# A change to a kernel

A Trainium2 kernel in Tile for eight cores. Each change is traced through the code before it is run; then its result is given, and at the end why.

## The reference

~~~python
import numpy as np
import jax
import jax.numpy as jnp
def _softmax(x, axis=-1):
    return jax.nn.softmax(x, axis=axis)
def _gelu(x):
    return jax.nn.gelu(x, approximate=True)
def _silu(x):
    return jax.nn.silu(x)
def _sigmoid(x):
    return jax.nn.sigmoid(x)
def _layernorm(x, axis=-1, eps=1e-05):
    m = jnp.mean(x, axis=axis, keepdims=True)
    v = jnp.var(x, axis=axis, keepdims=True)
    return (x - m) / jnp.sqrt(v + eps)
def _scatter_add(tgt, idx, src, axis=0):
    return tgt.at[idx].add(src)
def _segment_sum(src, seg, n):
    return jax.ops.segment_sum(src, seg, n)
kernel_name = 'mk_adj_preln_d2_adj_r2_bf4812'
def setup_float32(seed: int=0):
    np.random.seed(seed)
    _w = jnp.asarray
    def _rec_inputs():
        import jax
        import jax.numpy as jnp
        _gk = jax.random.key(0)
        x = -0.0005207 + 1.001 * jax.random.normal(jax.random.fold_in(_gk, 1), (8192, 128), jnp.float32)
        _a = jax.random.bernoulli(jax.random.fold_in(_gk, 2), 0.00195312, (8192, 8192))
        _a = jnp.logical_or(_a, jnp.swapaxes(_a, -1, -2))
        _a = jnp.logical_or(_a, jnp.eye(8192, dtype=bool))
        _af = _a.astype(jnp.float32)
        _af = _af * jax.random.uniform(jax.random.fold_in(_gk, 3), (8192, 8192), jnp.float32, 0.05, 1)
        adj = _af
        return (x, adj)
    x, adj = _rec_inputs()
    def _L0_gnn_setup():
        import jax, jax.numpy as jnp
        import numpy as np
        ALPHA = 0.1
        N, F = (8192, 128)
        key = jax.random.key(0)
        k1, k2, k3 = jax.random.split(key, 3)
        x = jax.random.normal(k1, (N, F), dtype=jnp.float32)
        adj = jax.random.uniform(k2, (N, N), dtype=jnp.float32)
        h = jax.random.normal(k3, (N, F), dtype=jnp.float32)
        return {'x': x, 'adj': adj, 'h': h}
    _L0_gnn_all = _L0_gnn_setup()
    _L0_gnn_in = {k: v for k, v in _L0_gnn_all.items() if k in ('h',)}
    del _L0_gnn_all
    def _L1_gnn_setup():
        import jax, jax.numpy as jnp
        import numpy as np
        N, DIM = (8192, 128)
        def _gru_cell(x, h, W_ih, W_hh, b_ih, b_hh):
            gi = x @ W_ih.T + b_ih
            gh = h @ W_hh.T + b_hh
            i_r, i_z, i_n = jnp.split(gi, 3, axis=-1)
            h_r, h_z, h_n = jnp.split(gh, 3, axis=-1)
            r = jax.nn.sigmoid(i_r + h_r)
            z = jax.nn.sigmoid(i_z + h_z)
            n = jnp.tanh(i_n + r * h_n)
            return (1.0 - z) * n + z * h
        key = jax.random.key(0)
        ks = jax.random.split(key, 8)
        states = jax.random.normal(ks[0], (N, DIM), dtype=jnp.float32)
        adj = jax.random.uniform(ks[1], (N, N), dtype=jnp.float32)
        s = 1.0 / np.sqrt(DIM)
        W_msg = jax.random.uniform(ks[2], (DIM, DIM), minval=-s, maxval=s, dtype=jnp.float32)
        b_msg = jax.random.uniform(ks[3], (DIM,), minval=-s, maxval=s, dtype=jnp.float32)
        W_ih = jax.random.uniform(ks[4], (3 * DIM, DIM), minval=-s, maxval=s, dtype=jnp.float32)
        W_hh = jax.random.uniform(ks[5], (3 * DIM, DIM), minval=-s, maxval=s, dtype=jnp.float32)
        b_ih = jax.random.uniform(ks[6], (3 * DIM,), minval=-s, maxval=s, dtype=jnp.float32)
        b_hh = jax.random.uniform(ks[7], (3 * DIM,), minval=-s, maxval=s, dtype=jnp.float32)
        return {'states': states, 'adj': adj, 'W_msg': W_msg, 'b_msg': b_msg, 'W_ih': W_ih, 'W_hh': W_hh, 'b_ih': b_ih, 'b_hh': b_hh}
    _L1_gnn_all = _L1_gnn_setup()
    _L1_gnn_in = {k: v for k, v in _L1_gnn_all.items() if k in ('W_msg', 'b_msg', 'W_ih', 'W_hh', 'b_ih', 'b_hh')}
    del _L1_gnn_all
    return {'x': x, 'adj': adj, 'L0_gnn_h': _L0_gnn_in['h'], 'L1_gnn_W_msg': _L1_gnn_in['W_msg'], 'L1_gnn_b_msg': _L1_gnn_in['b_msg'], 'L1_gnn_W_ih': _L1_gnn_in['W_ih'], 'L1_gnn_W_hh': _L1_gnn_in['W_hh'], 'L1_gnn_b_ih': _L1_gnn_in['b_ih'], 'L1_gnn_b_hh': _L1_gnn_in['b_hh']}
def reference_float32(x, adj, L0_gnn_h, L1_gnn_W_msg, L1_gnn_b_msg, L1_gnn_W_ih, L1_gnn_W_hh, L1_gnn_b_ih, L1_gnn_b_hh):
    import jax
    import jax.numpy as jnp
    def _L0_gnn_ref(x, adj, h):
        import jax, jax.numpy as jnp
        import numpy as np
        ALPHA = 0.1
        N, F = (8192, 128)
        return (1.0 - ALPHA) * (adj @ x) + ALPHA * h
    def _L1_gnn_ref(states, adj, W_msg, b_msg, W_ih, W_hh, b_ih, b_hh):
        import jax, jax.numpy as jnp
        import numpy as np
        N, DIM = (8192, 128)
        def _gru_cell(x, h, W_ih, W_hh, b_ih, b_hh):
            gi = x @ W_ih.T + b_ih
            gh = h @ W_hh.T + b_hh
            i_r, i_z, i_n = jnp.split(gi, 3, axis=-1)
            h_r, h_z, h_n = jnp.split(gh, 3, axis=-1)
            r = jax.nn.sigmoid(i_r + h_r)
            z = jax.nn.sigmoid(i_z + h_z)
            n = jnp.tanh(i_n + r * h_n)
            return (1.0 - z) * n + z * h
        agg = adj @ states
        msg = jax.nn.relu(agg @ W_msg.T + b_msg)
        return _gru_cell(msg, states, W_ih, W_hh, b_ih, b_hh)
    h = jnp.maximum(_layernorm(x, axis=-1), 0.0)
    x = x + _L0_gnn_ref(h, adj, L0_gnn_h)
    h = jnp.maximum(_layernorm(x, axis=-1), 0.0)
    x = x + _L1_gnn_ref(h, adj, L1_gnn_W_msg, L1_gnn_b_msg, L1_gnn_W_ih, L1_gnn_W_hh, L1_gnn_b_ih, L1_gnn_b_hh)
    return x
_drawn_inputs = setup_float32
def setup_float32(seed=0):
    import zlib
    import numpy as np
    out = dict(_drawn_inputs(seed))
    spreads = {}
    factors = {'L0_gnn_h': 3.516,
     'L1_gnn_b_msg': 55.502,
     'L1_gnn_W_hh': 3.674,
     'L1_gnn_b_ih': 22.98,
     'L1_gnn_b_hh': 30.311}
    for name, (base, spread) in spreads.items():
        noise = np.random.default_rng([zlib.crc32(name.encode()), seed]).standard_normal(out[name].shape)
        drawn = base * np.exp(spread * noise) if base else spread * noise
        out[name] = jnp.asarray(drawn.astype(out[name].dtype))
    for name, factor in factors.items():
        out[name] = (out[name] * factor).astype(out[name].dtype)
    return out
def setup_inputs():
    return {k: jnp.asarray(v).astype(jnp.bfloat16) for k, v in setup_float32(0).items()}
def reference(**inputs):
    out = reference_float32(**{k: v.astype(jnp.float32) for k, v in inputs.items()})
    return jax.tree.map(lambda v: v.astype(jnp.bfloat16), out)
~~~

## The kernel

This version passes the check below.

~~~python
from concourse import mybir
from concourse.replica_groups import get_cc_xor_peer_info
BF = mybir.dt.bfloat16
F32 = mybir.dt.float32
ACT = mybir.ActivationFunctionType
ALU = mybir.AluOpType
ENG = mybir.EngineType
CORES = ("core_a", "core_b", "hbm")
def input_shard_spec():
    return {"adj": (CORES, None), "x": (CORES, None), "L0_gnn_h": (CORES, None)}
def kernel(tc, ins, outs):
    nc = tc.nc
    adj, x, h = ins["adj"], ins["x"], ins["L0_gnn_h"]
    out = outs[0]
    def rows(ap):
        return ap.rearrange("(p t) f -> p (t f)", t=8)
    adj_v = adj.rearrange("(m b e) (R q k) -> b R e q m k", m=128, b=4, e=2, R=8, q=4)
    out_v = out.rearrange("(R p t) f -> p R (t f)", R=8, p=128, t=8)
    with (
        tc.sbuf_pool(name="big", bufs=1) as big,
        tc.sbuf_pool(name="land", bufs=7) as land,
        tc.sbuf_pool(name="const", bufs=1) as cp,
        tc.sbuf_pool(name="work", bufs=2) as wp,
        tc.sbuf_pool(name="gates", bufs=2) as gp,
        tc.psum_pool(name="psl1", bufs=1) as psl1,
        tc.psum_pool(name="psl0", bufs=2) as psl0,
        tc.psum_pool(name="psg", bufs=1) as psg,
        tc.psum_pool(name="pst", bufs=2) as pst,
    ):
        T = [big.tile([128, 32, 256], F32, name=f"T{b}") for b in range(4)]
        H0 = [big.tile([128, 8, 256], BF, name=f"H0_{k}") for k in range(4)]
        M1 = [big.tile([128, 8, 128], BF, name=f"M1_{t}") for t in range(8)]
        PIECES = [(0, slice(0, 128)), (1, slice(0, 128)), (2, slice(0, 128)), (3, slice(0, 96))]
        PIECES += [(3, slice(96, 128))]
        Y = [H0[b] for b in range(4)]
        xo = cp.tile([128, 8, 128], BF, name="xo")
        x_rows = rows(x)
        for k in range(2):
            nc.sync.dma_start(
                out=xo[:, 4 * k : 4 * k + 4, :].rearrange("p t f -> p (t f)"), in_=x_rows[:, 512 * k : 512 * k + 512]
            )
        ho = cp.tile([128, 8, 128], BF, name="ho")
        h0 = cp.tile([128, 8, 128], BF, name="h0")
        eps = cp.tile([128, 1], F32, name="eps")
        warm = cp.tile([128, 1], F32, name="warm")
        def stats(src, n, tag):
            st = wp.tile([128, n, 6], F32, name=f"st{tag}")
            mv = wp.tile([128, n, 2], F32, name=f"mv{tag}")
            for t in range(n):
                nc.vector.bn_stats(out=st[:, t, :], in_=src[:, t, :])
            for t in range(n):
                nc.vector.bn_aggr(out=mv[:, t, :], in_=st[:, t, :])
            return mv
        with (
            tc.collective(
                replica_groups=[list(range(8))], shared_outs=[t[:] for t in H0 + M1], sems=17
            ) as cc,
            tc.manual_schedule(engines={ENG.PE, ENG.DVE, ENG.Activation, ENG.Pool, ENG.SP}),
        ):
            def gather(k, dst, src):
                n = cc.remote_dma_broadcast_einops(dst, src, remote_sem=cc.sems[k], repeat="R p c -> S p R c")
                cc.wait_inc(cc.sems[k], n, acquire=[dst])
            def to_rank0(k, dst, ps, src):
                for arm in tc.SwitchCoreId([ENG.Pool]):
                    me = arm.logical % 8
                    masks = [
                        get_cc_xor_peer_info(arm.logical - me + r, r, node_id_4=arm.node_id_4).peer_dma_mask
                        for r in range(8)
                    ]
                    peer = get_cc_xor_peer_info(arm.logical, me, node_id_4=arm.node_id_4)
                    cc.remote_dma(
                        dst[ps, me, :], src, remote_sem=cc.sems[k], pid=peer.peer_pid,
                        routing_id=peer.peer_routing_id, dma_engine_mask=peer.peer_dma_mask,
                    )
                    if me == 0:
                        cc.wait_inc(cc.sems[k], sum(bin(m).count("1") for m in masks), acquire=[dst[ps]])
            def load(k):
                t, R = divmod(k, 8)
                b, e = divmod(t, 2)
                A = land.tile([128, 4, 256], BF, name="A")
                nc.sync.dma_start(out=A[:], in_=adj_v[b, R, e])
                nc.vector.transpose(
                    out=T[b][:, 4 * R : 4 * R + 4, 128 * e : 128 * e + 128].rearrange("p c (r s) -> p s c r", s=4),
                    in_=A[:].rearrange("p s k -> p (s k)").bitcast(F32).rearrange("p (s r c) -> p s c r", s=4, c=4),
                )
            nc.vector.memset(eps[:], 1e-5)
            nc.vector.memset(warm[:], 1.0)
            nc.scalar.activation(warm[:], warm[:], ACT.Sqrt)
            def ln0_stats(k):
                mv = stats(xo[:, 2 * k : 2 * k + 2, :], 2, f"a{k}")
                sd = wp.tile([128, 2], F32, name=f"sd{k}")
                nc.scalar.activation(sd[:], mv[:, :, 1], ACT.Sqrt, bias=eps[:])
                return mv, sd
            def ln0_apply(k, mv, sd):
                rs = wp.tile([128, 2], F32, name=f"rs{k}")
                nc.vector.reciprocal(out=rs[:], in_=sd[:])
                hk = h0[:, 2 * k : 2 * k + 2, :]
                if k % 2 == 0:
                    for t in range(2):
                        nc.vector.tensor_scalar(
                            out=hk[:, t, :], in0=xo[:, 2 * k + t, :], scalar1=mv[:, t, 0:1], scalar2=rs[:, t : t + 1],
                            op0=ALU.subtract, op1=ALU.mult,
                        )
                    nc.vector.tensor_scalar_max(out=hk, in0=hk, scalar1=0.0)
                else:
                    nn = wp.tile([128, 2], F32, name=f"nn{k}")
                    nc.vector.scalar_tensor_tensor(
                        out=nn[:], in0=mv[:, :, 0], scalar=-1.0, in1=rs[:], op0=ALU.mult, op1=ALU.mult
                    )
                    for t in range(2):
                        nc.scalar.activation(
                            hk[:, t, :], xo[:, 2 * k + t, :], ACT.Relu, bias=nn[:, t : t + 1], scale=rs[:, t : t + 1]
                        )
                gather(k, H0[k][:], hk.rearrange("p t f -> p (t f)"))
            s0, s1 = ln0_stats(0), ln0_stats(1)
            ln0_apply(0, *s0)
            s2 = ln0_stats(2)
            ln0_apply(1, *s1)
            s3 = ln0_stats(3)
            ln0_apply(2, *s2)
            ln0_apply(3, *s3)
            nc.scalar.activation(warm[:], warm[:], ACT.Sigmoid)
            wn = cp.tile([128, 8, 128], BF, name="wn")
            wt = cp.tile([128, 8, 128], BF, name="wt")
            bias = cp.tile([128, 4], F32, name="bias")
            idf = cp.tile([128, 128], F32, name="idf")
            idb = cp.tile([128, 128], BF, name="idb")
            nc.gpsimd.memset(idf[:], 0.0)
            nc.gpsimd.affine_select(
                out=idf[:], in_=idf[:], compare_op=ALU.not_equal, fill=1.0, base=0,
                pattern=[[-1, 128]], channel_multiplier=1,
            )
            nc.gpsimd.memset(wn[:, 7, :], 0.0)
            def side_loads(k):
                if k == 5:
                    nc.sync.dma_start(out=wn[:, 0, :], in_=ins["L1_gnn_W_msg"][:, :])
                if k in (8, 32):
                    lo = 512 * (k // 32)
                    nc.sync.dma_start(
                        out=ho[:].rearrange("p t f -> p (t f)")[:, lo : lo + 512], in_=rows(h)[:, lo : lo + 512]
                    )
                if k == 64:
                    for c in range(4):
                        for t, nm in ((1, "L1_gnn_W_ih"), (4, "L1_gnn_W_hh")):
                            nc.sync.dma_start(
                                out=wn[32 * c : 32 * c + 32, t : t + 3, :].rearrange("r t (a s) -> r (t a) s", s=32),
                                in_=ins[nm][:, 32 * c : 32 * c + 32].rearrange("(a r) s -> r a s", r=32),
                            )
                    nc.sync.dma_start(out=wn[0:3, 7, :], in_=ins["L1_gnn_b_ih"].rearrange("(o p) -> o p", o=3))
                    nc.sync.dma_start(out=wn[3:6, 7, :], in_=ins["L1_gnn_b_hh"].rearrange("(o p) -> o p", o=3))
                    nc.sync.dma_start(out=wn[6:7, 7, :], in_=ins["L1_gnn_b_msg"].rearrange("(o p) -> o p", o=1))
            wmT = wt[:, 0, :]
            wihT = [wt[:, 1 + i, :] for i in range(3)]
            whhT = [wt[:, 4 + i, :] for i in range(3)]
            bcol = cp.tile([128, 7], F32, name="bcol")
            b_r, b_z = bias[:, 0:1], bias[:, 1:2]
            b_in, b_hn, b_msg = bcol[:, 2:3], bcol[:, 5:6], bcol[:, 6:7]
            def weight_transposes(ts):
                for t in ts:
                    tp = pst.tile([128, 512], F32, name="tp")
                    tpb = tp[:].bitcast(BF)[:, 0:128]
                    nc.tensor.transpose(tpb, wn[:, t, :], idb[:])
                    if t < 7:
                        nc.scalar.copy(out=wt[:, t, :], in_=tpb)
                    else:
                        nc.scalar.copy(out=bcol[:], in_=tpb[:, 0:7])
                if 7 in ts:
                    nc.gpsimd.tensor_add(out=bias[:, 0:2], in0=bcol[:, 0:2], in1=bcol[:, 3:5])
            base = cp.tile([128, 8, 128], F32, name="base")
            x1 = base
            h1 = cp.tile([128, 8, 128], BF, name="h1")
            h1T = cp.tile([128, 8, 128], BF, name="h1T")
            acc1t = [psl1.tile([128, 512], F32, name=f"acc1_{b}") for b in range(2)]
            acc1 = [acc1t[b % 2][:, (b // 2) * 256 : (b // 2) * 256 + 256] for b in range(4)]
            def adjT(b, R, c, e):
                return T[b][:, 4 * R + c, :].bitcast(BF).rearrange("p (i e)->p i e", e=2)[:, :, e]
            def l0_mm(t, R, acc, js):
                b, e = divmod(t, 2)
                for j in js:
                    nc.tensor.matmul(
                        acc[:, 0:128], lhsT=adjT(b, R, j // 2, j % 2)[:, e * 128 : e * 128 + 128],
                        rhs=H0[j // 2][:, R, (j % 2) * 128 : (j % 2) * 128 + 128],
                        start=(R == 0 and j == 0), stop=(R == 7 and j == 7), skip_group_check=True,
                    )
            mhalf = cp.tile([128, 1], F32, name="mhalf")
            nc.gpsimd.memset(mhalf[:], -0.5)
            def post(t, acc):
                xt = x1[:, t, :]
                nc.vector.scalar_tensor_tensor(
                    out=xt, in0=acc[:, 0:128], scalar=0.9, in1=xt, op0=ALU.mult, op1=ALU.add
                )
                mv = stats(x1[:, t : t + 1, :], 1, "b")
                ve = wp.tile([128, 1], F32, name="ve")
                nc.vector.tensor_scalar_add(out=ve[:], in0=mv[:, 0, 1:2], scalar1=1e-5)
                rp = wp.tile([128, 1], F32, name="rp")
                nc.gpsimd.tensor_tensor(out=rp[:], in0=ve[:], in1=mhalf[:], op=ALU.pow)
                nm = wp.tile([128, 1], F32, name="nm")
                nc.vector.tensor_scalar_mul(out=nm[:], in0=mv[:, 0, 0:1], scalar1=-1.0)
                nn = wp.tile([128, 1], F32, name="nn")
                nc.gpsimd.tensor_mul(out=nn[:], in0=nm[:], in1=rp[:])
                nc.scalar.activation(h1[:, t, :], xt, ACT.Relu, bias=nn[:], scale=rp[:])
            def m_tr(t):
                tp = pst.tile([128, 512], F32, name="tp")
                tpb = tp[:].bitcast(BF)[:, 0:128]
                nc.tensor.transpose(tpb, h1[:, t, :], idb[:])
                nc.scalar.copy(out=h1T[:, t, :], in_=tpb)
            def m_mm(t):
                mp = pst.tile([128, 512], F32, name="tp")
                nc.tensor.matmul(mp[:, 0:128], lhsT=h1T[:, t, :], rhs=wmT, start=True, stop=True)
                m = wp.tile([128, 128], BF, name="m")
                nc.scalar.copy(out=m[:], in_=mp[:, 0:128])
                gather(4 + t, M1[t][:], m[:])
            opened = set()
            def l1_mm(t, b, es, half, ps=slice(0, 128), last=False):
                c, e = divmod(t, 2)
                o = acc1_v[b][:, es, ps]
                for R in range(4 * half, 4 * half + 4):
                    nc.tensor.matmul(
                        o, lhsT=M1[t][:, R, :], rhs=adjT(b, R, c, e).rearrange("k (e p) -> k e p", e=2)[:, es, ps],
                        start=(b % 2 not in opened), stop=(last and R == 4 * half + 3), skip_group_check=True,
                    )
                    opened.add(b % 2)
            BOTH = slice(0, 2)
            acc1_v = [acc1[b].rearrange("f (e p) -> f e p" if b < 3 else "f (p e) -> f e p", e=2) for b in range(4)]
            class Piece:
                def __init__(self, i):
                    self.i = i
                    self.b, self.ps = PIECES[i]
                    self.n = self.ps.stop - self.ps.start
                    self.hT = h1T[:, 2 * self.b : 2 * self.b + 2, self.ps]
                    self.zh, self.p1 = zhp[i % 2]
                def gate(self, nm, dt=F32):
                    return gp.tile([128, 2, 128], dt, name=nm)[:, :, self.ps]
                def last(self, half):
                    l1_mm(7, self.b, BOTH, half, self.ps, half == 1)
                def relu(self):
                    self.msg = wp.tile([128, 2, self.n], BF, name=f"msg{self.n}")
                    nc.scalar.activation(self.msg[:], acc1_v[self.b][:, :, self.ps], ACT.Relu, bias=b_msg)
                def pre(self):
                    pool, names = (psg, ("ga", "gb")) if self.i % 2 == 0 else (psl0, ("acc0", "acc0"))
                    ga, gb = [pool.tile([128, 512], F32, name=nm) for nm in names]
                    n = self.n
                    self.g = g = [
                        gt[:, o : o + 2 * n].rearrange("f (e p) -> f e p", e=2)
                        for gt, o in ((ga, 0), (ga, 2 * n), (gb, 0), (gb, 2 * n))
                    ]
                    for k, first in ((0, True), (1, False), (3, True)):
                        nc.tensor.matmul(
                            g[k], lhsT=whhT[min(k, 2)], rhs=self.hT, start=first, stop=False, skip_group_check=True
                        )
                def gates(self):
                    for k in (0, 2, 1):
                        nc.tensor.matmul(
                            self.g[k], lhsT=wihT[k], rhs=self.msg[:], start=False, stop=True, skip_group_check=True
                        )
                def sig_r(self):
                    self.r = self.gate("gr")
                    nc.scalar.activation(self.r, self.g[0], ACT.Sigmoid, bias=b_r)
                def sig_z(self):
                    self.z = self.gate("gz", BF)
                    nc.scalar.activation(self.z, self.g[1], ACT.Sigmoid, bias=b_z)
                def rh(self):
                    self.n2 = self.gate("gn2")
                    nc.vector.scalar_tensor_tensor(
                        out=self.n2, in0=self.g[3], scalar=b_hn, in1=self.r, op0=ALU.add, op1=ALU.mult
                    )
                def add(self):
                    nc.vector.tensor_add(out=self.n2, in0=self.n2, in1=self.g[2])
                def tanh(self):
                    self.nn = self.gate("gnn", BF)
                    nc.scalar.activation(self.nn, self.n2, ACT.Tanh, bias=b_in)
                def zc(self):
                    self.c = self.gate("gzc", BF)
                    nc.vector.tensor_scalar(
                        out=self.c, in0=self.z, scalar1=-1.0, scalar2=1.0, op0=ALU.mult, op1=ALU.add
                    )
                def zhm(self):
                    nc.vector.tensor_mul(out=self.zh[:, :, self.ps], in0=self.z, in1=self.hT)
                def prod(self):
                    nc.vector.tensor_mul(out=self.p1[:, :, self.ps], in0=self.nn, in1=self.c)
                def out_zh(self):
                    self.tp = pst.tile([128, 512], F32, name="tp")
                    self.back(self.zh, True)
                def out_p(self):
                    self.back(self.p1, False)
                def back(self, src, first):
                    for e in range(2):
                        nc.tensor.matmul(
                            self.tp[:, e * 128 : e * 128 + 128], lhsT=src[:, e, :], rhs=idb[:],
                            start=(first and e == 0), stop=not first, skip_group_check=True,
                        )
                def send(self):
                    b, ps = self.b, self.ps
                    yb = wp.tile([128, 2, 128], BF, name="yb")
                    nc.vector.tensor_add(
                        out=yb[ps], in0=self.tp[ps, 0:256].rearrange("p (t f) -> p t f", t=2),
                        in1=x1[ps, 2 * b : 2 * b + 2, :],
                    )
                    to_rank0(12 + self.i, Y[b], ps, yb[ps].rearrange("p t f -> p (t f)"))
                    nc.sync.dma_start(out=out_v[ps, :, 256 * b : 256 * b + 256], in_=Y[b][ps])
            zhp = [[cp.tile([128, 2, 128], BF, name=f"{nm}{k}") for nm in ("zh", "p1")] for k in range(2)]
            for pair in zhp:
                for z in pair:
                    nc.gpsimd.memset(z[:], 0.0)
            ahead = list(range(64))
            def load_to(k):
                while ahead and ahead[0] <= k:
                    side_loads(ahead[0])
                    load(ahead.pop(0))
                    if not ahead:
                        side_loads(64)
            LEAD = [1, 2, 2, 3, 3, 3, 3, 3]
            UNIT = 0.53
            units = [(t, i, half) for i in range(8) for t in range(7) for half in range(2)]
            now, ready = 12.0, {}
            def arrive(k):
                late = 0.4 * (k >= 8) + 0.4 * (k >= 32) + 0.73 * max(0, k // 8 - 1)
                return 25.1 + 0.794 * (k - 7) + late
            def fill_unit():
                for u in units:
                    t, i, half = u
                    if ready.get(t, 1e9) <= now and arrive(8 * i + 4 * half + 3) <= now:
                        units.remove(u)
                        l1_mm(t, i // 2, slice(i % 2, i % 2 + 1), half)
                        return True
                return False
            load_to(2)
            nc.vector.tensor_copy(out=idb[:], in_=idf[:])
            load_to(4)
            accs, pending = {}, []
            def run_pending():
                nonlocal now
                for p in list(pending):
                    if p[0] <= now:
                        pending.remove(p)
                        p[1](*p[2:])
                        now += 0.07
            HEAD = 6
            for t in range(8):
                acc = psl0.tile([128, 512], F32, name="acc0")
                if t == 0:
                    load_to(HEAD)
                    for q in range(4):
                        for R in range(HEAD):
                            l0_mm(0, R, acc, (2 * q, 2 * q + 1))
                            now += 0.14
                    weight_transposes([0])
                    now = max(now, arrive(HEAD))
                for R in range(8):
                    if t == 0 and R < HEAD:
                        continue
                    k = 8 * t + R
                    load_to(k + LEAD[t])
                    while now < arrive(k):
                        run_pending()
                        if fill_unit():
                            now += UNIT / 2
                        else:
                            now += 0.1
                    run_pending()
                    l0_mm(t, R, acc, range(8))
                    now += UNIT
                    if R == 5 + 2 * (t == 0):
                        nc.vector.scalar_tensor_tensor(
                            out=base[:, t, :], in0=ho[:, t, :], scalar=0.1, in1=xo[:, t, :], op0=ALU.mult, op1=ALU.add
                        )
                post(t, acc)
                start = max(now + 0.15, arrive(min(63, 8 * t + 7 + LEAD[t])) - 0.17)
                pending.append((start + 2.4, m_tr, t))
                pending.append((start + 3.0, m_mm, t))
                ready[t] = start + (8.2 if t < 7 else 7.0)
            weigh = [now + 6.0]
            while now < ready[7]:
                run_pending()
                if weigh and weigh[0] <= now:
                    for t in (1, 4):
                        nc.vector.transpose(
                            out=wt[:, t : t + 3, :].rearrange("p t f -> p (t f)"),
                            in_=wn[:, t : t + 3, :].rearrange("p t f -> p (t f)"),
                        )
                    weight_transposes([7])
                    weigh.pop(0)
                    now += 0.07
                if fill_unit():
                    now += UNIT / 2
                else:
                    now += 0.1
            print("left", len(units), now, ready)
            for p in pending:
                p[1](*p[2:])
            blocks = [[] for _ in PIECES]
            for t in range(7):
                for half in range(2):
                    for b in range(4):
                        left = [e for e in range(2) if (t, 2 * b + e, half) in units]
                        if b < 3 or len(left) == 1:
                            for e in left:
                                blocks[b].append(((t, b, slice(e, e + 1), half), 0.27))
                        elif left:
                            for i in range(3, len(PIECES)):
                                n = PIECES[i][1].stop - PIECES[i][1].start
                                blocks[i].append(((t, b, BOTH, half, PIECES[i][1]), UNIT * n / 128))
            LAT = {"PE": 0.22, "ACT": 0.2, "DVE": 0.15}
            ops = []
            def op(eng, dur, fn, *deps):
                ops.append((eng, dur, fn, deps))
                return len(ops) - 1
            done = {}
            for i in range(len(PIECES)):
                P = Piece(i)
                n = P.n
                fill = [op("PE", dt, (lambda args=args: l1_mm(*args))) for args, dt in blocks[i]]
                h0_ = op("PE", UNIT * n / 128, lambda P=P: P.last(0), *fill)
                h1_ = op("PE", UNIT * n / 128, lambda P=P: P.last(1), h0_)
                free = [done[i - 2, "prod"], done[i - 2, "send"]] if i > 1 else []
                pre = op("PE", 0.4 * n / 128, P.pre, *free, *([h1_] if i == 3 else [done[3, "last"]] if i == 4 else []))
                done[i, "last"] = h1_
                relu = op("ACT", 0.15 + 0.21 * n / 128, P.relu, h1_, *free)
                gates = op("PE", 0.4 * n / 128, P.gates, relu, pre)
                r = op("ACT", 0.15 + 0.21 * n / 128, P.sig_r, gates)
                rh = op("DVE", 0.13 + 0.27 * n / 128, P.rh, r)
                z = op("ACT", 0.15 + 0.21 * n / 128, P.sig_z, gates, r)
                add = op("DVE", 0.07 + 0.27 * n / 128, P.add, rh)
                tanh = op("ACT", 0.19 + 0.21 * n / 128, P.tanh, add)
                zc = op("DVE", 0.07 + 0.13 * n / 128, P.zc, z)
                zhm = op("DVE", 0.07 + 0.13 * n / 128, P.zhm, z)
                done[i, "prod"] = op("DVE", 0.07 + 0.13 * n / 128, P.prod, tanh, zc)
                ozh = op("PE", 0.14, P.out_zh, zhm, *free)
                o = op("PE", 0.14, P.out_p, done[i, "prod"], ozh)
                done[i, "send"] = op("DVE", 0.34, P.send, o)
            finish, clock = {}, {"PE": 0.0, "ACT": 0.0, "DVE": 0.0}
            left = list(range(len(ops)))
            rank = {k: (ops[k][2].__name__ == "<lambda>" and not ops[k][3], k) for k in left}
            while left:
                best = None
                for k in left:
                    eng, dur, fn, deps = ops[k]
                    if any(d not in finish for d in deps):
                        continue
                    est = max([clock[eng]] + [finish[d] + (LAT[ops[d][0]] if ops[d][0] != eng else 0.06 * (eng != "PE")) for d in deps])
                    if best is None or (est, rank[k]) < best[0]:
                        best = ((est, rank[k]), k)
                (est, _), k = best
                eng, dur, fn, deps = ops[k]
                fn()
                clock[eng] = finish[k] = est + dur
                left.remove(k)
~~~

## The check

Each version is built for the chip and then run in the instruction-level simulator with its race detector on. The run must end, and the outputs must be finite and agree with the reference within bounds. A version can fail by a data race, a semaphore race, a deadlock, NaN or inf, wrong values, a read of memory that it has not written, or a refusal by the build. The simulator fills memory that was never written with NaN and refuses most reads of bytes that still belong to an earlier tile. Tile gives a tile its slot at its first write; tiles of one tag take their slots in the order in which the code first writes them, while other ready work may be reordered; a deadlock over slots is found when the kernel is built.

## Change 1, to the kernel above

~~~diff
--- before.py
+++ after.py
@@ -14,7 +14,7 @@
     out = outs[0]
     def rows(ap):
         return ap.rearrange("(p t) f -> p (t f)", t=8)
-    adj_v = adj.rearrange("(m b e) (R q k) -> b R e q m k", m=128, b=4, e=2, R=8, q=4)
+    adj_v = adj.rearrange("(m b e) (R q k) -> b R e m (q k)", m=128, b=4, e=2, R=8, q=4)
     out_v = out.rearrange("(R p t) f -> p R (t f)", R=8, p=128, t=8)
     with (
         tc.sbuf_pool(name="big", bufs=1) as big,
@@ -78,7 +78,7 @@
                 t, R = divmod(k, 8)
                 b, e = divmod(t, 2)
                 A = land.tile([128, 4, 256], BF, name="A")
-                nc.sync.dma_start(out=A[:], in_=adj_v[b, R, e])
+                nc.sync.dma_start(out=A[:].rearrange("p s k -> p (s k)"), in_=adj_v[b, R, e])
                 nc.vector.transpose(
                     out=T[b][:, 4 * R : 4 * R + 4, 128 * e : 128 * e + 128].rearrange("p c (r s) -> p s c r", s=4),
                     in_=A[:].rearrange("p s k -> p (s k)").bitcast(F32).rearrange("p (s r c) -> p s c r", s=4, c=4),
~~~

### Trace

1. The diff, in order.
   - Hunk 1: `adj_v` goes from the order `b R e q m k` to `b R e m (q k)`. It is a view of the DRAM input `adj`, so one load's source is [128, 1024] where it was [4, 128, 256].
   - Hunk 2: in `load(k)`, the DMA destination `A[:]` becomes `A[:].rearrange("p s k -> p (s k)")`, shape [128, 1024]. The tag `A` with 7 slots stays, and so does the transpose that reads `A`. No semaphore, PSUM bank or pool changes.

2. Is the new view legal? Each core holds 1024 rows of `adj` (128·4·2) and 8192 columns (8·4·256). Inside one R, q has stride 256 and k stride 1 with count 256, so `(q k)` merges into one run of 1024 bf16, 2048 bytes. `A` has 4·256 contiguous bf16 per partition, again 2048 bytes. The two shapes are equal, the partition is dim 0 alone, and the queue is SP with no cast. The DMA is legal.

3. Does the transfer still write all of `A` before the transpose reads it? 128·1024 elements were written before and are written now, so no byte stays unwritten. The tile and its reader are unchanged, so the dependency between load and transpose stands, and the slot rotation over 7 is the same. Nothing is left for a race or a deadlock here.

4. Which element lands where in the old code? The shapes differed, [4, 128, 256] into [128, 4, 256], so the elements pair in flat order. Row j = 128q + m of the source goes to p = j // 4, s = j % 4. That is p = 32q + m//4, s = m%4. Examples: q=0, m=5 goes to partition 1, s 1; q=1, m=0 to partition 32, s 0; q=3, m=127 to partition 127, s 3. The column block q therefore selected the quadrant of partitions.

5. What does the transpose make of that? It works in 32×32 blocks, which the Trainium skill states for VectorE: no data leaves its block of 32 partitions. The input is 512 fp32 words per partition, viewed as s=4, r=32, c=4. Input partition 32a + j, position (s, c, r), goes to output partition 32a + r, column 128e + 4j + s of `T[b][:, 4R+c, :]`. With the old placement a = q, j = m//4 and s = m%4, so the column is 128e + m and the partition 32q + r.

6. What does the consumer expect? `adjT(b, R, c, e)` takes partition p and half e of each fp32 pair. Word r·4 + c of block q is source column 1024R + 256q + 8r + 2c + e = 1024R + 8(32q + r) + 2c + e, which is node 8p + t of core R with t = 2c + e. `rows(x)` puts node 8p + t on partition p, and `H0[j // 2][:, R, ...]` is read on those partitions. The old layout agrees exactly, which also confirms the flat pairing of step 4.

7. The same trace for the new code. The source row m goes to partition m, and block q goes to s = q. The transpose sends it to partition 32(m//32) + r, column 128e + 4(m%32) + q. At m=0, q=0 both agree. At m=0, q=1: the value belongs on partition 32 + r, column 128e + 0; it lands on partition r, column 128e + 1. At m=64, q=2: wanted partition 64 + r, column 64; found partition 64 + r, column 2. At m=127, q=3 both agree at partition 96 + r, column 127.

8. Could another line undo this? The output pattern `"p c (r s) -> p s c r"` and the input view are unchanged, and `H0`, `M1` and `adjT` too. The quadrant now carries m//32 where the contraction needs q, so `l0_mm` multiplies adjacency entries by features of other nodes and sums them into other output rows. `l1_mm` reads the same `T`.

9. How large is the error? About 33 nonzeros per row, weights 0.05 to 1, are paired with wrong nodes. `post` adds 0.9 of that sum to `x1`, which reaches the output through `send`. The spread of such a sum is of order 2, far above bf16 rounding. All values stay finite: each source entry is real data, and the variance has 1e-5 added.

10. Weighing: legality, coverage and ordering close in steps 2 and 3. The permutation of `T` is certain on every schedule, for every load from k=0 to 63. The forecast is finite but wrong outputs.

Verdict before the run: it gives wrong values (chance of passing: 3 in 100).

### Result

The version gave wrong values.

~~~text
AssertionError: relative error 4.785718e-01 > 2e-2
assert 0.4785718159241155 < 0.02
~~~

## Why change 1 failed

Another version passed the same check. Against the failing version (the hunks that bear on the fault; 3 others are left out):

~~~diff
--- before.py
+++ after.py
@@ -14,7 +14,7 @@
     out = outs[0]
     def rows(ap):
         return ap.rearrange("(p t) f -> p (t f)", t=8)
-    adj_v = adj.rearrange("(m b e) (R q k) -> b R e m (q k)", m=128, b=4, e=2, R=8, q=4)
+    adj_v = adj.rearrange("(m b e) (R q k) -> b R e q m k", m=128, b=4, e=2, R=8, q=4)
     out_v = out.rearrange("(R p t) f -> p R (t f)", R=8, p=128, t=8)
     with (
         tc.sbuf_pool(name="big", bufs=1) as big,
@@ -78,7 +78,7 @@
                 t, R = divmod(k, 8)
                 b, e = divmod(t, 2)
                 A = land.tile([128, 4, 256], BF, name="A")
-                nc.sync.dma_start(out=A[:].rearrange("p s k -> p (s k)"), in_=adj_v[b, R, e])
+                nc.sync.dma_start(out=A[:], in_=adj_v[b, R, e])
                 nc.vector.transpose(
                     out=T[b][:, 4 * R : 4 * R + 4, 128 * e : 128 * e + 128].rearrange("p c (r s) -> p s c r", s=4),
                     in_=A[:].rearrange("p s k -> p (s k)").bitcast(F32).rearrange("p (s r c) -> p s c r", s=4, c=4),
~~~

The message reports a relative error of 0.479, finite values. The cause is the changed load: `adj_v` became `b R e m (q k)` and its destination `A[:].rearrange("p s k -> p (s k)")`.

In the passing kernel the source [4, 128, 256] and the destination [128, 4, 256] pair in flat order. Source row 128q + m lands on partition 32q + m//4, slot s = m%4, so the partition quadrant carries the column block q. The VectorE transpose keeps data inside blocks of 32 partitions, which the Trainium skill states, and its output pattern then puts q on partition 32q + r and row m on column 128e + m.

After the change row m lies on partition m and q is the slot. The transpose was not altered, so the word goes to partition 32(m//32) + r, column 128e + 4(m%32) + q. `adjT` feeds these entries to `l0_mm` and `l1_mm` against features of other nodes, into other output rows.

In the repair, hunk 1 restores `b R e q m k` and hunk 2 restores `out=A[:]`. They cure the fault, since the quadrant carries q again. A chip would compute the same wrong sums: the layout follows from the access patterns and the 32×32 transpose, not from a checker's rule.

The trace in hindsight. The forecast was right, for the real cause. Steps 4 to 7 decided it: flat pairing to partition 32q + m//4, then the 32×32 block transpose, then the mismatch at m=0, q=1 and m=64, q=2. The recounts agree: 1024 columns per R, 2048 bytes per partition, column 4(m%32) + q, agreement at m=127, q=3.



Step 4 rested on flat pairing of unequal shapes; step 6 tested it against `rows(x)` and `H0`, and the passing run supports it. Step 9 estimated the error's size only roughly; the message gives 0.479 against 0.02. The result settles that the build accepts the [128, 1024] load, which step 2 had argued.

To carry over. When a load's access pattern before a 32×32 VectorE transpose is changed, follow one off-diagonal element (here q=1, m=0) through DMA, transpose and matmul view, and check that the partition quadrant still carries the contraction's block index.
